# A change to a kernel

A Trainium2 kernel in Tile. Each change is traced through the code before it is run; then its result is given, and at the end why.

## The inputs

From the reference program:

~~~python
kernel_name = 'mk_xattn_ffn_d4_seqx_r4_221e99'
~~~

The reference program's inputs, by name, type and shape:

~~~text
x: float32 [16, 256, 256]
ctx_1024: float32 [16, 256, 256]
L0_xattn_w_q: float32 [256, 256]
L0_xattn_w_k: float32 [256, 256]
L0_xattn_w_v: float32 [256, 256]
L0_xattn_w_o: float32 [256, 256]
L0_xattn_b_q: float32 [256]
L0_xattn_b_k: float32 [256]
L0_xattn_b_v: float32 [256]
L0_xattn_b_o: float32 [256]
L0_ffn_w_gate: float32 [1024, 256]
L0_ffn_w_up: float32 [1024, 256]
L0_ffn_w_down: float32 [256, 1024]
L1_xattn_igate_kernel: float32 [768, 4]
L1_xattn_igate_bias: float32 [4]
L1_xattn_fgate_kernel: float32 [768, 4]
L1_xattn_fgate_bias: float32 [4]
L1_xattn_outnorm_scale: float32 [256]
L1_ffn_W: float32 [256, 256]
L1_ffn_Wp: float32 [64, 256]
L1_ffn_bp: float32 [64]
L1_ffn_sim: float32 [64, 4]
L1_ffn_temp: float32 [1]
L1_ffn_Wd0: float32 [1, 256]
L1_ffn_Wu0: float32 [256, 1]
L1_ffn_Wd1: float32 [2, 256]
L1_ffn_Wu1: float32 [256, 2]
L1_ffn_Wd2: float32 [4, 256]
L1_ffn_Wu2: float32 [256, 4]
L1_ffn_Wd3: float32 [8, 256]
L1_ffn_Wu3: float32 [256, 8]
L2_xattn_ln_gamma: float32 [256]
L2_xattn_ln_beta: float32 [256]
L2_xattn_w_q: float32 [256, 1024]
L2_xattn_w_kv: float32 [256, 2048]
L2_xattn_w_out: float32 [1024, 256]
L2_xattn_b_out: float32 [256]
L2_xattn_gate: float32 [1]
L2_ffn_clip_x: float32 [1]
L2_ffn_clip_down: float32 [1]
L2_ffn_w_gate: float32 [704, 256]
L2_ffn_w_up: float32 [704, 256]
L2_ffn_w_down: float32 [256, 704]
L3_xattn_Wq: float32 [256, 256]
L3_xattn_Wk: float32 [256, 256]
L3_xattn_Wv: float32 [256, 256]
L3_xattn_Wo: float32 [256, 256]
L3_ffn_W1: float32 [8, 256, 1024]
L3_ffn_b1: float32 [8, 1024]
L3_ffn_W2: float32 [8, 1024, 256]
L3_ffn_b2: float32 [8, 256]
L3_ffn_Wg: float32 [256, 8]
L3_ffn_bg: float32 [8]
~~~

## The kernel

This version passes the check below. Parts that the changes do not touch are left out, as marked.

~~~python
import math
from contextlib import ExitStack
import concourse.bass as bass
import concourse.tile as tile
from concourse import mybir
from concourse.masks import make_identity
from concourse._compat import with_exitstack
F32 = mybir.dt.float32
BF16 = mybir.dt.bfloat16
I32 = mybir.dt.int32
AF = mybir.ActivationFunctionType
ALU = mybir.AluOpType
AX = mybir.AxisListType
PSUM = bass.MemoryType.PSUM
P = 128
B = 16
S = 256
D = 256
NT = B * S // P
MAGIC = 1.5 * 2.0**23
# ... lines 21 to 27 stand in the diff
    "w_l1a": [("gk", 128, (6, 8)), ("gb", 128, (8,)), ("os", 128, (256,))],
    "w_l1f": [
        ("sim", 64, (4,)), ("bp", 64, (1,)), ("temp", 128, (1,)), ("wp", 128, (2, 64)),
        ("wd", 128, (2, 15)), ("wu", 15, (256,)), ("w", 128, (2, 256)),
    ],
    "w_l2a": [
        ("gamma", 128, (2,)), ("beta", 128, (2,)), ("gate", 128, (1,)), ("bo", 128, (256,)),
        ("wq", 128, (2, 1024)), ("wk", 128, (2, 1024)), ("wv", 128, (2, 1024)), ("wo", 128, (8, 256)),
    ],
    "w_l2f": [
        ("cx", 128, (1,)), ("cd", 128, (1,)),
# ... lines 39 to 45 stand in the diff
def _width(spec):
    return sum(math.prod(s) for _, _, s in spec)
@with_exitstack
def kernel_body(ctx: ExitStack, tc: tile.TileContext, a: dict, out: bass.AP):
    nc = tc.nc
    x_v = a["x"].rearrange("(b t p) d -> b p t d", t=2, p=P)
    out_v = out.rearrange("(b t p) d -> b p t d", t=2, p=P)
    ctx_v = a["ctx"].rearrange("(b t p) d -> b p t d", t=2, p=P)
    ctxT_v = a["ctxT"]
    const = ctx.enter_context(tc.tile_pool(name="const", bufs=1))
    xp = ctx.enter_context(tc.tile_pool(name="x", bufs=1))
    stat = ctx.enter_context(tc.tile_pool(name="stat", bufs=2))
    ident = const.tile([P, P], F32, name="ident")
    make_identity(nc, ident)
    ident_h = const.tile([P, P], BF16, name="ident_h")
    nc.vector.tensor_copy(ident_h, ident)
    ones = const.tile([P, P], F32, name="ones")
    nc.gpsimd.memset(ones, 1.0)
    eps5 = const.tile([P, 1], F32, name="eps5")
# ... lines 65 to 67 left out
    X = [xp.tile([P, 2, D], F32, name=f"x{b}") for b in range(B)]
    for b in range(B):
        nc.sync.dma_start(X[b], x_v[b])
    def pool(stack, name, bufs, space=None):
        kw = {} if space is None else {"space": space}
        return stack.enter_context(tc.tile_pool(name=name, bufs=bufs, reuse_waits="tile", **kw))
# ... lines 74 to 76 left out
        for name, parts, shape in SPECS[key]:
# ... lines 78 to 85 left out
    def new_stats():
        return stat.tile([P, NT, 2], F32, tag="mv", name="mv")
    def tile_stats(mv, i, src):
        st = stat.tile([P, 6], F32, tag="bn", name="bn", bufs=4)
        nc.vector.bn_stats(out=st, in_=src)
        nc.vector.bn_aggr(out=mv[:, i, :], in_=st)
    def batch_stats(mv, b):
        for t in range(2):
            tile_stats(mv, 2 * b + t, X[b][:, t, :])
    def inv_std(mv):
        r = stat.tile([P, NT], F32, tag="rstd", name="rstd")
        nc.scalar.activation(r, mv[:, :, 1], AF.Sqrt, bias=eps5)
        nc.vector.reciprocal(r, r)
        return r
    def normalize(dst, src, mv, r, i):
        nc.vector.tensor_scalar(dst, src, mv[:, i, 0:1], r[:, i : i + 1], ALU.subtract, ALU.mult)
    def normalized_T(b, mv, r, wk, ps, dst, dst_off=0):
        xn = wk.tile([P, 2, D], F32, tag="xn", name="xn")
        for t in range(2):
            normalize(xn[:, t, :], X[b][:, t, :], mv, r, 2 * b + t)
        pt = ps.tile([P, 2, S], F32, tag="misc", name="xnT_ps")
        for c in range(2):
            for t in range(2):
                nc.tensor.transpose(pt[:, c, t * P : (t + 1) * P], xn[:, t, c * P : (c + 1) * P], ident)
        nc.scalar.copy(dst[:, :, dst_off : dst_off + S], pt)
    mv = new_stats()
    for b in range(B):
        batch_stats(mv, b)
    def bcast_max(col, wk, ps):
        t1 = ps.tile([1, P], F32, tag="misc", name="gm_ps")
        nc.tensor.transpose(t1, col, ident)
        m1 = wk.tile([1, 1], F32, tag="gm1", name="gm1")
        nc.vector.tensor_reduce(m1, t1, AX.X, ALU.max)
        t2 = ps.tile([P, 1], F32, tag="misc", name="gmb_ps")
        nc.tensor.matmul(t2, lhsT=ones[0:1, :], rhs=m1, start=True, stop=True)
# ... lines 121 to 179 stand in the diff
                                nc.tensor.matmul(
                                    pp[:, g, :],
                                    lhsT=wt[:, c, (g0 + g) * P : (g0 + g + 1) * P],
                                    rhs=src[:, c, :],
# ... lines 184 to 340 stand in the diff
        with ExitStack() as st:
            qp = pool(st, "l0fq", 1)
            ps = pool(st, "l0fps", 2, PSUM)
            wq = {
                "wg": qp.tile([P, 2, 1024], BF16, name="l0g"),
                "wu": qp.tile([P, 2, 1024], BF16, name="l0u"),
                "wd": qp.tile([P, 8, 256], BF16, name="l0d"),
# ... lines 348 to 350 left out
            for j, n in enumerate(("wg", "wu", "wd")):
                nc.vector.tensor_reduce(tot[:, j : j + 1], w[n], AX.XY, ALU.add, apply_absolute_value=True)
            pt = ps.tile([P, 3], F32, tag="ht", name="tot_ps", bufs=1)
            nc.tensor.matmul(pt, lhsT=ones, rhs=tot, start=True, stop=True)
            nc.vector.tensor_scalar(deq, pt, 1.0 / (1024 * 256), 1e-5, ALU.mult, ALU.max)
            sc = qp.tile([P, 3], F32, name="l0sc")
# ... lines 357 to 362 left out
            def quantize(dst, src, tagc, eng):
# ... lines 364 to 366 left out
                step = wk.tile([P, 1], F32, tag=f"st{tagc}", name="step")
# ... lines 368 to 375 left out
            def enter(i):
                b, t = divmod(i, 2)
                xn = wk.tile([P, D], F32, tag="xn", name="xn")
                normalize(xn, X[b][:, t, :], mv, rstd, i)
                xq = wk.tile([P, D], BF16, tag="xq", name="xq")
                step = quantize(xq, xn, "x", nc.vector)
                gs = wk.tile([P, 2], F32, tag="gs", name="gs", bufs=3)
                nc.vector.tensor_scalar(gs, deq[:, 0:2], step, None, ALU.mult)
                pt = ps.tile([P, 2, P], BF16, tag="xt", name="xqT_ps", bufs=1)
# ... lines 385 to 430 left out
        new = new_stats()
        rstd = inv_std(mv)
# ... lines 433 to 489 left out
                pF = ps.tile([P, 2, 64], F32, tag="misc", name="F_ps")
# ... lines 491 to 495 left out
                pA = ps.tile([64, 2, P], F32, tag="misc", name="aT_ps")
# ... lines 497 to 501 left out
                pM = ps.tile([P, 2, 64], F32, tag="misc", name="M_ps")
# ... lines 503 to 535 left out
                def weigh(b, h):
                    e, v = made.pop((b, h)), va[b]
                    if h == 0:
                        accs[b] = [ps.tile([P, 4, 65], F32, tag=f"acc{t}", name=f"acc{t}_ps") for t in range(2)]
                    a0, a1 = accs[b]
                    nc.tensor.matmul(a0[:, h, :], lhsT=e[:, 0:128], rhs=v[:, 0, h, :], start=True, stop=True)
                    nc.tensor.matmul(a1[:, h, :], lhsT=e[:, 128:256], rhs=v[:, 0, h, :], start=True, stop=False)
                    nc.tensor.matmul(a1[:, h, :], lhsT=e[:, 256:384], rhs=v[:, 1, h, :], start=False, stop=True)
                    if h == 3:
                        del va[b]
                        epilogue(b)
# ... lines 547 to 623 left out
    def l1_ffn(mv):
        new = new_stats()
        rstd = inv_std(mv)
        with ExitStack() as st:
# ... lines 628 to 634 left out
            pn = ps.tile([64, 4], F32, tag="misc", name="sim_ps")
# ... lines 636 to 646 left out
            for b in range(B):
# ... lines 648 to 657 left out
                pr = ps.tile([P, 2, 20], F32, tag="r", name="r_ps")
# ... lines 659 to 686 left out
            for b in range(B):
                pt = ps.tile([15, 2, P], F32, tag="r", name="rdT_ps")
# ... lines 689 to 692 left out
                po = ps.tile([P, 2, D], F32, tag="misc", name="out_ps")
                for t in range(2):
                    for c in range(2):
                        nc.tensor.matmul(
                            po[:, t, :], lhsT=xT[b][:, c, t * P : (t + 1) * P], rhs=w["w"][:, c, :], start=(c == 0), stop=False
                        )
                    nc.tensor.matmul(po[:, t, :], lhsT=rdT[:, t, :], rhs=w["wu"], start=False, stop=True)
                nc.vector.tensor_tensor(X[b], po, X[b], ALU.add)
                batch_stats(new, b)
        return new
    def l2_attn(mv, w):
        with ExitStack() as st:
            wp = pool(st, "l2at", 1)
# ... lines 706 to 714 stand in the diff
        nc.gpsimd.tensor_scalar(dst, tmp, -MAGIC, 1.0, ALU.add, ALU.mult)
    def l2_ffn(mv, w):
        new = new_stats()
        rstd = inv_std(mv)
        I = 704
        NC = 6
        psz = [P] * 5 + [64]
        with ExitStack() as st:
            qp = pool(st, "l2fq", 1)
            wk = pool(st, "l2fwk", 2)
            ps = pool(st, "l2fps", 2, PSUM)
# ... lines 726 to 744 left out
            for wt, step, name in ((wgT, stepg, "wg"), (wuT, stepu, "wu")):
                for lo, hi, np_ in ((0, 5, P), (5, 6, 64)):
                    inv = weight_steps(step[:np_, lo:hi], w[name][:np_, lo:hi, :], np_)
                    for c in range(lo, hi):
                        q = wk.tile([P, D], BF16, tag="wq", name="wqr", bufs=4)
                        round_clip(q[:np_], w[name][:np_, c, :], inv[:np_, c - lo : c - lo + 1], w[name][:np_, c, :])
                        pt = ps.tile([P, 2, P], BF16, tag="misc", name="wT_ps")
# ... lines 752 to 756 left out
            for t in range(2):
                q = wk.tile([P, I], BF16, tag="wqd", name="wqd")
                round_clip(q, w["wd"][:, t, :], inv[:, t : t + 1], w["wd"][:, t, :])
                pt = ps.tile([P, NC, P], BF16, tag="misc", name="wdT_ps")
# ... lines 761 to 764 left out
            pd = ps.tile([P, 2, P], F32, tag="misc", name="sd_ps")
# ... lines 766 to 779 left out
                xn = wk.tile([P, D], F32, tag="xn", name="xn")
# ... lines 781 to 796 left out
            for tb in range(NB):
                pt = ps.tile([P, 2, 512], BF16, tag="misc", name="xqT_ps")
                for j in range(4):
                    i = 4 * tb + j
                    b, t = divmod(i, 2)
                    xn = wk.tile([P, D], F32, tag="xn", name="xn")
# ... lines 803 to 829 left out
            for tb in range(NB):
# ... lines 831 to 835 left out
                for b in (2 * tb, 2 * tb + 1):
                    pd = ps.tile([P, 2, D], F32, tag="d", name="d_ps")
                    for t in range(2):
                        cols = slice(((2 * b + t) % 4) * P, ((2 * b + t) % 4 + 1) * P)
# ... lines 840 to 842 left out
                            )
                    y = wk.tile([P, 2, D], F32, tag="y", name="y")
                    nc.vector.tensor_tensor(y, pd, sdb.unsqueeze(1).to_broadcast([P, 2, D]), ALU.mult)
                    nc.gpsimd.tensor_tensor(X[b], X[b], y, ALU.add)
                    batch_stats(new, b)
        return new
# ... lines 849 to 855 stand in the diff
        N = B * S
        TT = 256
        NTILE = 2 * N // TT + NE - 1
        NH = NTILE * TT // P
        with ExitStack() as st:
            big = pool(st, "l3big", 1)
            wk = pool(st, "l3wk", 2)
            dram = pool(st, "l3dram", 1, bass.MemoryType.DRAM)
            w = load_pack(big, "w_l3f")
            rev = countdown(big, NE, "rev8")
            xs = dram.tile([N + P, D], F32, name="xs")
            acc = dram.tile([N + P, D], F32, name="acc")
# ... lines 868 to 894 left out
            with ExitStack() as s1:
                ps = pool(s1, "l3ps", 2, PSUM)
                for b in range(B):
                    xn = wk.tile([P, 2, D], F32, tag="xn", name="xn", bufs=3)
# ... lines 899 to 901 left out
                    pt = ps.tile([P, 2, S], F32, tag="misc", name="xnT_ps")
# ... lines 903 to 933 left out
                pc = ps.tile([P, 2, NT * NE], F32, tag="misc", name="count_ps")
# ... lines 935 to 942 left out
                before = big.tile([P, NE, NT], F32, name="before")
# ... lines 944 to 946 left out
                tiles = big.tile([P, NE], F32, name="tiles")
# ... lines 948 to 960 left out
                slot = big.tile([P, 2, NT], F32, name="slot")
# ... lines 962 to 984 left out
                CH = 8
                for k0 in range(0, 2 * NT, CH):
                    c, i0 = divmod(k0, NT)
                    row = wk.tile([P, CH, P], F32, tag="row", name="row")
# ... lines 989 to 1001 left out
                    col = wk.tile([P, CH, 2, NH], F32, tag="col", name="col")
# ... lines 1003 to 1017 left out
                spare = wk.tile([P, 1], F32, tag="spare", name="spare")
# ... lines 1019 to 1031 left out
                    pb = ps.tile([P, 2, D], F32, tag="misc", name="b2_ps")
# ... lines 1033 to 1129 left out
        mv = l0_attn(mv, wa)
        mv = l0_ffn(mv, wf)
    mv = l1_attn(mv)
    with ExitStack() as st:
        wf = load_pack(pool(st, "l2fw", 1), "w_l2f")
        with ExitStack() as st2:
            wa = load_pack(pool(st2, "l2aw", 1), "w_l2a")
            mv = l1_ffn(mv)
            mv = l2_attn(mv, wa)
        mv = l2_ffn(mv, wf)
    mv = l3_attn(mv)
    l3_ffn(mv)
def _arrays(i):
    import numpy as np
# ... lines 1144 to 1154 stand in the diff
        return np.broadcast_to(v.reshape(1, -1), (P, v.size))
    def padded(w, n):
        z = np.zeros((n,) + w.shape[1:], w.dtype)
        z[: w.shape[0]] = w
        return z
    f = lambda k: np.asarray(i[k])
# ... lines 1161 to 1168 stand in the diff
        "w_l0f": dict(
            wg=chunks(f("L0_ffn_w_gate").T), wu=chunks(f("L0_ffn_w_up").T), wd=chunks(f("L0_ffn_w_down").T)
        ),
        "w_l1a": dict(
            gk=chunks(np.concatenate([f("L1_xattn_igate_kernel"), f("L1_xattn_fgate_kernel")], axis=1)),
            gb=rows(np.concatenate([f("L1_xattn_igate_bias"), f("L1_xattn_fgate_bias")])),
            os=rows(f("L1_xattn_outnorm_scale")),
        ),
        "w_l1f": dict(
            sim=f("L1_ffn_sim"), bp=f("L1_ffn_bp").reshape(64, 1), temp=rows(f("L1_ffn_temp")),
            wp=chunks(f("L1_ffn_Wp").T),
            wd=chunks(np.concatenate([f(f"L1_ffn_Wd{j}") for j in range(4)], axis=0).T),
            wu=np.concatenate([f(f"L1_ffn_Wu{j}") for j in range(4)], axis=1).T,
            w=chunks(f("L1_ffn_W").T),
        ),
        "w_l2a": dict(
            gamma=f("L2_xattn_ln_gamma").reshape(2, P).T, beta=f("L2_xattn_ln_beta").reshape(2, P).T,
            gate=rows(f("L2_xattn_gate")), bo=rows(f("L2_xattn_b_out")),
            wq=chunks(f("L2_xattn_w_q")), wk=chunks(kv[:, :1024]), wv=chunks(kv[:, 1024:]),
            wo=chunks(f("L2_xattn_w_out")),
        ),
        "w_l2f": dict(
            cx=rows(f("L2_ffn_clip_x")), cd=rows(f("L2_ffn_clip_down")),
            wg=chunks(padded(f("L2_ffn_w_gate"), 768)), wu=chunks(padded(f("L2_ffn_w_up"), 768)),
# ... lines 1193 to 1199 stand in the diff
            wg=chunks(f("L3_ffn_Wg")), bg=rows(f("L3_ffn_bg")), b2=f("L3_ffn_b2"),
        ),
    }
    ctx = f("ctx_1024")
    out = {
        "x": f("x").reshape(B * S, D),
        "ctx": ctx.reshape(B * S, D),
        "ctxT": ctx.reshape(B, S, 2, P).transpose(0, 3, 2, 1),
        "w1": np.concatenate(
            [
                f("L3_ffn_W1").reshape(8, 2, P, 1024).transpose(0, 2, 1, 3).reshape(8 * P, 2048),
# ... lines 1211 to 1219 left out
        for name, np_, shape in spec:
# ... lines 1221 to 1238 left out
~~~

## The check

Each version is built for the chip and then run in the instruction-level simulator with its race detector on. The run must end, and the outputs must be finite and agree with the reference within bounds. A version can fail by a data race, a semaphore race, a deadlock, NaN or inf, wrong values, a read of memory that it has not written, or a refusal by the build. The simulator fills memory that was never written with NaN and refuses most reads of bytes that still belong to an earlier tile. Tile gives a tile its slot at its first write; tiles of one tag take their slots in the order in which the code first writes them, while other ready work may be reordered; a deadlock over slots is found when the kernel is built.

## Change 1, to the kernel above

~~~diff
--- before.py
+++ after.py
@@ -21,7 +21,7 @@
 NEG = -1.0e30
 SPECS = {
     "w_l0a": [
-        ("wq", 128, (2, 512)), ("wk", 128, (2, 512)), ("bq", 128, (4,)), ("bk", 128, (4,)),
+        ("wq", 128, (2, 256)), ("wk", 128, (2, 256)), ("bq", 128, (2,)), ("bk", 128, (2,)),
         ("wv", 128, (2, 256)), ("bv", 128, (256,)), ("wo", 128, (2, 256)), ("bo", 128, (256,)),
     ],
     "w_l0f": [("wg", 128, (2, 1024)), ("wu", 128, (2, 1024)), ("wd", 128, (8, 256))],
@@ -39,7 +39,7 @@
         ("wg", 128, (6, 256)), ("wu", 128, (6, 256)), ("wd", 128, (2, 704)),
     ],
     "w_l3a": [
-        ("wq", 128, (2, 512)), ("wk", 128, (2, 512)), ("wv", 128, (2, 256)), ("wo", 128, (2, 256)),
+        ("wq", 128, (2, 256)), ("wk", 128, (2, 256)), ("wv", 128, (2, 256)), ("wo", 128, (2, 256)),
     ],
     "w_l3f": [("wg", 128, (2, 8)), ("bg", 128, (8,)), ("b2", 8, (256,))],
 }
@@ -121,59 +121,52 @@
         m = wk.tile([P, 1], F32, tag="gmb", name="gmb")
         nc.vector.tensor_copy(m, t2)
         return m
-    def softmax_attention(tag, w, mv, dh, scale, q_bias=None, k_bias=None, v_bias=None, norm2=None, add_bias=None, out_gate=None):
-        slot = max(32, dh)
-        hpg = P // slot
-        G = 16 // hpg
-        hpa = 256 // dh
-        nv = 16 * dh
-        nacc = 16 // hpa
+    def wide_attention(w, mv, gamma, beta, add_bias, out_gate):
+        SCALE = 0.125
         new = new_stats()
         rstd = inv_std(mv)
         with ExitStack() as st:
-            wk = pool(st, f"{tag}wk", 2)
-            ps = pool(st, f"{tag}ps", 2, PSUM)
-            if norm2 is not None:
-                mv2 = stat.tile([P, NT, 2], F32, tag="mv2", name="mv2", bufs=1)
-                for b in range(B):
-                    for t in range(2):
-                        tmp = wk.tile([P, D], F32, tag="n1", name="n1")
-                        normalize(tmp, X[b][:, t, :], mv, rstd, 2 * b + t)
-                        tile_stats(mv2, 2 * b + t, tmp)
-                rstd2 = inv_std(mv2)
+            one = pool(st, "l2one", 1)
+            wk = pool(st, "l2wk", 2)
+            ps = pool(st, "l2ps", 2, PSUM)
+            scale2 = one.tile([P, NT], F32, name="scale2")
+            nc.vector.tensor_tensor(scale2, rstd, rstd, ALU.mult)
+            nc.vector.tensor_tensor(scale2, scale2, mv[:, :, 1], ALU.mult)
+            nc.scalar.activation(scale2, scale2, AF.Sqrt, bias=eps5)
+            nc.vector.reciprocal(scale2, scale2)
+            nc.vector.tensor_tensor(scale2, scale2, rstd, ALU.mult)
+            i64 = ident.rearrange("p (a b) -> p a b", b=64)
+            col = one.tile([P, 1], F32, name="mcol")
+            nc.vector.tensor_reduce(col, i64[:, :, 0:3], AX.XY, ALU.add)
+            minus = one.tile([P, P], BF16, name="minus")
+            nc.vector.tensor_scalar(minus, col.to_broadcast([P, P]), -1.0, None, ALU.mult)
+            tops = [one.tile([P, 2, 2, 64], BF16, name=f"tops{i}") for i in range(2)]
+            for t in tops:
+                nc.gpsimd.memset(t, 0.0)
             state = {}
             def prologue(b):
                 cT = wk.tile([P, 2, S], F32, tag="cT", name="cT", bufs=3)
                 nc.sync.dma_start(cT, ctxT_v[b])
                 xT = wk.tile([P, 2, S], F32, tag="xT", name="xT")
-                if norm2 is None:
-                    normalized_T(b, mv, rstd, wk, ps, xT)
-                else:
-                    gamma, beta = norm2
-                    xn = wk.tile([P, 2, D], F32, tag="xn", name="xn")
+                xn = wk.tile([P, 2, D], F32, tag="xn", name="xn")
+                for t in range(2):
+                    i = 2 * b + t
+                    normalize(xn[:, t, :], X[b][:, t, :], mv, scale2, i)
+                pt = ps.tile([P, 2, S], F32, tag="misc", name="xnT_ps")
+                for c in range(2):
                     for t in range(2):
-                        i = 2 * b + t
-                        normalize(xn[:, t, :], X[b][:, t, :], mv, rstd, i)
-                        normalize(xn[:, t, :], xn[:, t, :], mv2, rstd2, i)
-                    pt = ps.tile([P, 2, S], F32, tag="misc", name="xnT_ps")
-                    for c in range(2):
-                        for t in range(2):
-                            nc.tensor.transpose(pt[:, c, t * P : (t + 1) * P], xn[:, t, c * P : (c + 1) * P], ident)
-                    for c in range(2):
-                        nc.vector.tensor_scalar(
-                            xT[:, c, :], pt[:, c, :], gamma[:, c : c + 1], beta[:, c : c + 1], ALU.mult, ALU.add
-                        )
-                if add_bias is not None:
-                    for t in range(2):
-                        nc.gpsimd.tensor_tensor(X[b][:, t, :], X[b][:, t, :], add_bias, ALU.add)
+                        nc.tensor.transpose(pt[:, c, t * P : (t + 1) * P], xn[:, t, c * P : (c + 1) * P], ident)
+                for c in range(2):
+                    nc.vector.tensor_scalar(
+                        xT[:, c, :], pt[:, c, :], gamma[:, c : c + 1], beta[:, c : c + 1], ALU.mult, ALU.add
+                    )
+                for t in range(2):
+                    nc.gpsimd.tensor_tensor(X[b][:, t, :], X[b][:, t, :], add_bias, ALU.add)
                 yield
-                qT = wk.tile([P, G, S], F32, tag="qT", name="qT")
-                kT = wk.tile([P, G, S], F32, tag="kT", name="kT")
-                for dst, wt, src, bias, sc in (
-                    (kT, w["wk"], cT, k_bias, None),
-                    (qT, w["wq"], xT, q_bias, scale),
-                ):
-                    for g0 in range(0, G, 2):
+                q = wk.tile([P, 8, S], F32, tag="q", name="q")
+                k = wk.tile([P, 8, S], F32, tag="k", name="k")
+                for dst, wt, src, sc in ((k, w["wk"], cT, 1.0), (q, w["wq"], xT, SCALE)):
+                    for g0 in range(0, 8, 2):
                         pp = ps.tile([P, 2, S], F32, tag="misc", name="qk_ps")
                         for g in range(2):
                             for c in range(2):
@@ -184,157 +177,394 @@
                                     start=(c == 0),
                                     stop=(c == 1),
                                 )
-                        if bias is not None:
-                            for g in range(2):
-                                bb = bias[:, g0 + g : g0 + g + 1]
-                                nc.vector.tensor_scalar(dst[:, g0 + g, :], pp[:, g, :], bb, 1.0 if sc is None else sc, ALU.add, ALU.mult)
-                        elif sc is not None:
-                            nc.scalar.mul(dst[:, g0 : g0 + 2, :], pp, sc)
-                        else:
-                            nc.scalar.copy(dst[:, g0 : g0 + 2, :], pp)
+                        nc.scalar.mul(dst[:, g0 : g0 + 2, :], pp, sc)
                         yield
-                v = wk.tile([P, 2, nv], F32, tag="v", name="v")
-                nn = min(nv, 512)
-                per = 512 // nn
-                for k0 in range(0, 2, per):
-                    for n0 in range(0, nv, nn):
-                        pv = ps.tile([P, per, nn], F32, tag="misc", name="v_ps")
-                        for k in range(per):
-                            for c in range(2):
-                                nc.tensor.matmul(
-                                    pv[:, k, :],
-                                    lhsT=cT[:, c, (k0 + k) * P : (k0 + k + 1) * P],
-                                    rhs=w["wv"][:, c, n0 : n0 + nn],
-                                    start=(c == 0),
-                                    stop=(c == 1),
-                                )
-                        dst = v[:, k0 : k0 + per, n0 : n0 + nn]
-                        if v_bias is not None:
-                            nc.vector.tensor_tensor(dst, pv, v_bias.unsqueeze(1).to_broadcast([P, per, nn]), ALU.add)
-                        else:
-                            nc.scalar.copy(dst, pv)
+                v = wk.tile([P, 2, 1024], F32, tag="v", name="v")
+                for t in range(2):
+                    for n0 in range(0, 1024, 512):
+                        pv = ps.tile([P, 512], F32, tag="misc", name="v_ps")
+                        for c in range(2):
+                            nc.tensor.matmul(
+                                pv,
+                                lhsT=cT[:, c, t * P : (t + 1) * P],
+                                rhs=w["wv"][:, c, n0 : n0 + 512],
+                                start=(c == 0),
+                                stop=(c == 1),
+                            )
+                        nc.scalar.copy(v[:, t, n0 : n0 + 512], pv)
                         yield
-                o = wk.tile([P, 2, nv], F32, tag="o", name="o")
-                rs = wk.tile([P, 2, 16], F32, tag="rs", name="rs")
-                state[b] = dict(qT=qT, kT=kT, v=v, o=o, rs=rs)
-            def scores(b, h):
+                oT = wk.tile([P, 8, S], F32, tag="oT", name="oT")
+                state[b] = dict(q=q, k=k, v=v, oT=oT)
+            def scores(n):
+                b, g = divmod(n, 8)
                 s = state[b]
-                g, r0 = h // hpg, (h % hpg) * slot
-                sp = ps.tile([P, 2, S], F32, tag="s", name="s_ps")
+                sp = [ps.tile([P, 2, S], F32, tag="s", name="s_ps") for _ in range(2)]
                 for t in range(2):
+                    for j in range(2):
+                        rows = slice(64 * j, 64 * j + 64)
+                        nc.tensor.matmul(
+                            sp[j][:, t, :],
+                            lhsT=s["q"][rows, g, t * P : (t + 1) * P],
+                            rhs=s["k"][rows, g, :],
+                            start=True,
+                            stop=True,
+                        )
+                top = wk.tile([P, 2, 2], F32, tag="top", name="top", bufs=3)
+                for j in range(2):
+                    nc.vector.tensor_reduce(top[:, :, j], sp[j], AX.X, ALU.max)
+                parts = tops[n % 2]
+                rest = wk.tile([P, 2, 2], F32, tag="rest", name="rest", bufs=3)
+                nc.gpsimd.tensor_copy(parts[:, :, :, 0], top)
+                nc.gpsimd.tensor_tensor(rest, top, parts[:, :, :, 0], ALU.subtract)
+                nc.gpsimd.tensor_copy(parts[:, :, :, 1], rest)
+                nc.gpsimd.tensor_tensor(parts[:, :, :, 2], rest, parts[:, :, :, 1], ALU.subtract)
+            def top_rows(n):
+                pt = ps.tile([P, S], BF16, tag="misc", name="top_ps")
+                for t in range(2):
+                    nc.tensor.transpose(pt[:, t * P : (t + 1) * P], tops[n % 2][:, t].rearrange("p j x -> p (j x)"), ident_h)
+                mT = wk.tile([P, S], BF16, tag="mT", name="mT", bufs=3)
+                nc.scalar.copy(mT, pt)
+                state[n // 8]["m", n % 8] = mT
+            def flipped(n):
+                b, g = divmod(n, 8)
+                s = state[b]
+                mT = s.pop(("m", g))
+                tp = [ps.tile([P, 2, S], F32, tag="t", name="t_ps") for _ in range(2)]
+                for j in range(2):
+                    rows = slice(64 * j, 64 * j + 64)
                     nc.tensor.matmul(
-                        sp[:, t, :],
-                        lhsT=s["qT"][r0 : r0 + slot, g, t * P : (t + 1) * P],
-                        rhs=s["kT"][r0 : r0 + slot, g, :],
+                        tp[j],
+                        lhsT=minus[rows, :],
+                        rhs=mT[rows, :].unsqueeze(1).to_broadcast([64, 2, S]),
                         start=True,
-                        stop=True,
+                        stop=False,
                     )
-                nm = wk.tile([P, 2], F32, tag="nm", name="nm", bufs=4)
-                nc.vector.tensor_reduce(nm, sp, AX.X, ALU.max, negate=True)
-                e = wk.tile([P, 2, S], F32, tag="e", name="e", bufs=4)
-                for t in range(2):
-                    nc.scalar.activation(
-                        e[:, t, :], sp[:, t, :], AF.Exp, bias=nm[:, t : t + 1], accum_out=s["rs"][:, t, h : h + 1]
-                    )
-                s["e", h] = e
-            def flip(b, h):
+                for k in range(2):
+                    for j in range(2):
+                        rows = slice(64 * j, 64 * j + 64)
+                        nc.tensor.matmul(
+                            tp[j][:, k, :],
+                            lhsT=s["k"][rows, g, k * P : (k + 1) * P],
+                            rhs=s["q"][rows, g, :],
+                            start=False,
+                            stop=(k == 1),
+                        )
+                for j in range(2):
+                    e = wk.tile([P, 2, S], F32, tag="e", name="e", bufs=6)
+                    nc.scalar.activation(e, tp[j], AF.Exp)
+                    es = wk.tile([P, S], F32, tag="es", name="es", bufs=6)
+                    nc.gpsimd.tensor_tensor(es, e[:, 0, :], e[:, 1, :], ALU.add)
+                    s["e", g, j] = e, es
+            def weigh(n):
+                b, g = divmod(n, 8)
                 s = state[b]
-                e = s.pop(("e", h))
-                pt = ps.tile([P, 2, S], F32, tag="pt", name="pt_ps")
+                es = [s.pop(("e", g, j)) for j in range(2)]
+                acc = ps.tile([P, 2, S], F32, tag="acc", name="acc_ps")
                 for k in range(2):
-                    for t in range(2):
-                        nc.tensor.transpose(pt[:, k, t * P : (t + 1) * P], e[:, t, k * P : (k + 1) * P], ident)
-                eT = wk.tile([P, 2, S], F32, tag="eT", name="eT", bufs=4)
-                nc.vector.tensor_copy(eT, pt)
-                s["eT", h] = eT
-            def weigh(b, h):
-                s = state[b]
-                eT = s.pop(("eT", h))
-                hh = h % hpa
-                if hh == 0:
-                    s["acc"] = ps.tile([P, 2, hpa, dh], F32, tag="acc", name="acc_ps")
-                acc = s["acc"]
-                for t in range(2):
-                    for k in range(2):
+                    for j in range(2):
                         nc.tensor.matmul(
-                            acc[:, t, hh, :],
-                            lhsT=eT[:, k, t * P : (t + 1) * P],
-                            rhs=s["v"][:, k, h * dh : (h + 1) * dh],
+                            acc[64 * j : 64 * j + 64, 0, :],
+                            lhsT=s["v"][:, k, (2 * g + j) * 64 : (2 * g + j + 1) * 64],
+                            rhs=es[j][0][:, k, :],
                             start=(k == 0),
                             stop=(k == 1),
                         )
-                if hh == hpa - 1:
-                    h0 = h - hpa + 1
-                    ri = wk.tile([P, 2, hpa], F32, tag="ri", name="ri")
-                    nc.vector.reciprocal(ri, s["rs"][:, :, h0 : h + 1])
-                    for t in range(2):
-                        nc.vector.tensor_tensor(
-                            s["o"][:, t, h0 * dh : (h + 1) * dh].rearrange("p (h d) -> p h d", h=hpa),
-                            acc[:, t],
-                            ri[:, t, :].unsqueeze(2).to_broadcast([P, hpa, dh]),
-                            ALU.mult,
-                        )
-                if h == 15:
+                for j in range(2):
+                    nc.tensor.matmul(
+                        acc[64 * j : 64 * j + 64, 1, :], lhsT=ones[:, 0:64], rhs=es[j][1], start=True, stop=True
+                    )
+                r = wk.tile([P, S], F32, tag="r", name="r")
+                nc.vector.reciprocal(r, acc[:, 1, :])
+                nc.vector.tensor_tensor(s["oT"][:, g, :], acc[:, 0, :], r, ALU.mult)
+                if g == 7:
                     tasks.append(epilogue(b))
             def epilogue(b):
-                o = state.pop(b)["o"]
                 yield
-                nch = nv // P
-                oT = wk.tile([P, nch, S], F32, tag="oT", name="oT")
-                for c0 in range(0, nch, 2):
-                    pt = ps.tile([P, 2, S], F32, tag="misc", name="oT_ps")
-                    for c in range(2):
-                        for t in range(2):
-                            nc.tensor.transpose(
-                                pt[:, c, t * P : (t + 1) * P], o[:, t, (c0 + c) * P : (c0 + c + 1) * P], ident
-                            )
-                    nc.scalar.copy(oT[:, c0 : c0 + 2, :], pt)
-                    yield
+                s = state.pop(b)
                 po = ps.tile([P, 2, D], F32, tag="misc", name="out_ps")
                 for t in range(2):
-                    for c in range(nch):
+                    for c in range(8):
                         nc.tensor.matmul(
                             po[:, t, :],
-                            lhsT=oT[:, c, t * P : (t + 1) * P],
+                            lhsT=s["oT"][:, c, t * P : (t + 1) * P],
                             rhs=w["wo"][:, c, :],
                             start=(c == 0),
-                            stop=(c == nch - 1),
+                            stop=(c == 7),
                         )
-                if out_gate is None:
-                    nc.vector.tensor_tensor(X[b], po, X[b], ALU.add)
+                    if t == 0:
+                        yield
+                nc.vector.scalar_tensor_tensor(X[b], po, out_gate, X[b], ALU.mult, ALU.add)
+                batch_stats(new, b)
+            tasks = []
+            def step():
+                if tasks and next(tasks[0], tasks) is tasks:
+                    tasks.pop(0)
+            tasks.append(prologue(0))
+            while tasks:
+                step()
+            pairs = 8 * B
+            for i in range(pairs + 4):
+                if i < pairs:
+                    while i // 8 not in state:
+                        step()
+                    scores(i)
+                if 0 <= i - 1 < pairs:
+                    top_rows(i - 1)
+                if 0 <= i - 2 < pairs:
+                    flipped(i - 2)
+                step()
+                if 0 <= i - 3 < pairs:
+                    weigh(i - 3)
+                if i % 8 == 2 and i // 8 + 1 < B:
+                    tasks.append(prologue(i // 8 + 1))
+                step()
+                step()
+            while tasks:
+                step()
+        return new
+    def narrow_attention(tag, w, mv, q_bias=None, k_bias=None, v_bias=None, add_bias=None):
+        SCALE = 0.25
+        new = new_stats()
+        rstd = inv_std(mv)
+        with ExitStack() as st:
+            one = pool(st, f"{tag}one", 1)
+            wk = pool(st, f"{tag}wk", 2)
+            ps = pool(st, f"{tag}ps", 2, PSUM)
+            i32 = ident.rearrange("p (a b) -> p a b", b=32)
+            mask, spare, spread, q_mul, q_add, k_add = [], [], [], [], [], []
+            block = one.tile([P, 4], F32, name="block")
+            nc.vector.tensor_reduce(block, i32, AX.X, ALU.add)
+            for par in range(2):
+                m = one.tile([P, 1], F32, name=f"mask{par}")
+                nc.vector.tensor_reduce(m, i32[:, :, 16 * par : 16 * par + 16], AX.XY, ALU.add)
+                s = one.tile([P, 1], F32, name=f"spare{par}")
+                nc.vector.tensor_reduce(s, i32[:, :, 16 - 16 * par], AX.X, ALU.add)
+                r = one.tile([P, 4, 32], F32, name=f"spread{par}")
+                nc.gpsimd.memset(r, 0.0)
+                nc.vector.tensor_scalar(
+                    r[:, :, 16 * par : 16 * par + 16], block.unsqueeze(2).to_broadcast([P, 4, 16]), s, None, ALU.mult
+                )
+                qm = one.tile([P, 1], F32, name=f"qmul{par}")
+                nc.vector.tensor_scalar(qm, m, SCALE, None, ALU.mult)
+                ka = one.tile([P, 2], F32, name=f"kadd{par}")
+                if k_bias is None:
+                    nc.vector.tensor_scalar(ka[:, 0:1], s, -1.0, None, ALU.mult)
+                    nc.vector.tensor_copy(ka[:, 1:2], ka[:, 0:1])
                 else:
-                    nc.vector.scalar_tensor_tensor(X[b], po, out_gate, X[b], ALU.mult, ALU.add)
+                    nc.vector.tensor_scalar(ka, k_bias, m, s, ALU.mult, ALU.subtract)
+                qa = one.tile([P, 2], F32, name=f"qadd{par}")
+                if q_bias is None:
+                    nc.gpsimd.memset(qa, 0.0)
+                else:
+                    nc.vector.tensor_scalar(qa, q_bias, qm, None, ALU.mult)
+                mask.append(m)
+                spare.append(s)
+                spread.append(r.rearrange("p a b -> p (a b)"))
+                q_mul.append(qm)
+                q_add.append(qa)
+                k_add.append(ka)
+            tops = [[one.tile([P, 2, P], F32, name=f"top{par}{i}") for i in range(2)] for par in range(2)]
+            vals = [one.tile([P, 2, 8, 48], F32, name=f"vals{i}") for i in range(3)]
+            for t in tops[0] + tops[1] + vals:
+                nc.gpsimd.memset(t, 0.0)
+            for t in vals:
+                nc.gpsimd.memset(t[:, :, :, 16:17], 1.0)
+            state = {}
+            def prologue(b):
+                cT = wk.tile([P, 2, S], F32, tag="cT", name="cT", bufs=3)
+                nc.sync.dma_start(cT, ctxT_v[b])
+                xT = wk.tile([P, 2, S], F32, tag="xT", name="xT")
+                normalized_T(b, mv, rstd, wk, ps, xT)
+                if add_bias is not None:
+                    for t in range(2):
+                        nc.gpsimd.tensor_tensor(X[b][:, t, :], X[b][:, t, :], add_bias, ALU.add)
+                yield
+                q = [wk.tile([P, 2, S], F32, tag=f"q{par}", name="q", bufs=3) for par in range(2)]
+                k = [wk.tile([P, 2, S], F32, tag=f"k{par}", name="k", bufs=3) for par in range(2)]
+                for dst, wt, s_, mul, add, bias in (
+                    (k, w["wk"], cT, mask, k_add, k_bias),
+                    (q, w["wq"], xT, q_mul, q_add, q_bias),
+                ):
+                    pp = ps.tile([P, 2, S], F32, tag="misc", name="qk_ps")
+                    for g in range(2):
+                        for c in range(2):
+                            nc.tensor.matmul(
+                                pp[:, g, :],
+                                lhsT=wt[:, c, g * P : (g + 1) * P],
+                                rhs=s_[:, c, :],
+                                start=(c == 0),
+                                stop=(c == 1),
+                            )
+                    for par in range(2):
+                        if dst is q and par == 1:
+                            for g in range(2):
+                                nc.vector.tensor_scalar(
+                                    dst[par][:, g, :], pp[:, g, :], mul[par], add[par][:, g : g + 1], ALU.mult, ALU.add
+                                )
+                        elif bias is None:
+                            nc.scalar.activation(dst[par], pp, AF.Identity, scale=mul[par], bias=add[par][:, 0:1])
+                        else:
+                            for g in range(2):
+                                nc.scalar.activation(
+                                    dst[par][:, g, :], pp[:, g, :], AF.Identity, scale=mul[par], bias=add[par][:, g : g + 1]
+                                )
+                    yield
+                v = vals[b % 3]
+                pv = ps.tile([P, 2, D], F32, tag="misc", name="v_ps")
+                for t in range(2):
+                    for c in range(2):
+                        nc.tensor.matmul(
+                            pv[:, t, :],
+                            lhsT=cT[:, c, t * P : (t + 1) * P],
+                            rhs=w["wv"][:, c, :],
+                            start=(c == 0),
+                            stop=(c == 1),
+                        )
+                for par in range(2):
+                    d_ = v[:, :, :, 32 * par : 32 * par + 16].rearrange("p t h d -> p (t h) d")
+                    s_ = pv.rearrange("p t (h x) -> p (t h) x", x=32)[:, :, 16 * par : 16 * par + 16]
+                    if v_bias is None:
+                        nc.scalar.copy(d_, s_)
+                    else:
+                        for t in range(2):
+                            vb = v_bias.rearrange("p (h x) -> p h x", x=32)[:, :, 16 * par : 16 * par + 16]
+                            nc.vector.tensor_tensor(
+                                d_[:, 8 * t : 8 * t + 8, :], s_[:, 8 * t : 8 * t + 8, :], vb, ALU.add
+                            )
+                yield
+                oT = wk.tile([P, 2, S], F32, tag="oT", name="oT", bufs=3)
+                state[b] = dict(q=q, k=k, v=v, oT=oT)
+            def score_mms(n, half):
+                b, quad = divmod(n, 4)
+                s, g, par = state[b], quad // 2, quad % 2
+                made = []
+                for j in (2 * half, 2 * half + 1):
+                    rows = slice(32 * j, 32 * j + 32)
+                    sp = ps.tile([P, 2, S], F32, tag="s", name="s_ps", bufs=3)
+                    mms = [
+                        (sp[:, t, :], s["q"][par][rows, g, t * P : (t + 1) * P], s["k"][par][rows, g, :]) for t in range(2)
+                    ]
+                    made.append((j, sp, mms))
+                return made
+            def maxima(n, made):
+                par = n % 2
+                top = tops[par][(n // 2) % 2]
+                for j, sp, _ in made:
+                    col = 32 * j + 16 - 16 * par
+                    nc.vector.tensor_reduce(top[:, :, col], sp, AX.X, ALU.max)
+            def top_rows(n):
+                b, quad = divmod(n, 4)
+                s, g, par = state[b], quad // 2, quad % 2
+                top = tops[par][(n // 2) % 2]
+                pt = ps.tile([P, S], F32, tag="misc", name="top_ps")
+                for t in range(2):
+                    nc.tensor.transpose(pt[:, t * P : (t + 1) * P], top[:, t, :], ident)
+                qq = s["q"][par][:, g, :]
+                nc.vector.tensor_tensor(qq, qq, pt, ALU.add)
+            def flipped_mms(n, half):
+                b, quad = divmod(n, 4)
+                s, g, par = state[b], quad // 2, quad % 2
+                made = []
+                for j in (2 * half, 2 * half + 1):
+                    rows = slice(32 * j, 32 * j + 32)
+                    tp = ps.tile([P, 2, S], F32, tag="t", name="t_ps", bufs=2)
+                    mms = [
+                        (tp[:, k, :], s["k"][par][rows, g, k * P : (k + 1) * P], s["q"][par][rows, g, :]) for k in range(2)
+                    ]
+                    made.append((j, tp, mms))
+                return made
+            def exps(n, made):
+                for j, tp, _ in made:
+                    e = wk.tile([P, 2, S], F32, tag="e", name="e", bufs=8)
+                    nc.scalar.activation(e, tp, AF.Exp)
+                    state[n // 4]["e", n % 4, j] = e
+            def weigh(n):
+                b, quad = divmod(n, 4)
+                s, g, par = state[b], quad // 2, quad % 2
+                if par == 0:
+                    s["acc"] = ps.tile([P, 2, S], F32, tag="acc", name="acc_ps", bufs=1)
+                acc = s["acc"]
+                es = [s.pop(("e", quad, j)) for j in range(4)]
+                for k in range(2):
+                    for j in range(4):
+                        nc.tensor.matmul(
+                            acc[32 * j : 32 * j + 32, par, :],
+                            lhsT=s["v"][:, k, 4 * g + j, 16 * par : 16 * par + 32],
+                            rhs=es[j][:, k, :],
+                            start=(k == 0),
+                            stop=(k == 1),
+                        )
+                o = wk.tile([P, S], F32, tag=f"o{par}", name="o", bufs=3)
+                nc.scalar.copy(o, acc[:, par, :])
+                s["o", par] = o
+                if par == 1:
+                    tasks.append(settle(b, g, [s.pop(("o", i)) for i in range(2)]))
+            def settle(b, g, o):
+                s = state[b]
+                yield
+                pr = ps.tile([P, S], F32, tag="misc", name="sum_ps")
+                for par in range(2):
+                    nc.tensor.matmul(pr, lhsT=spread[par], rhs=o[par], start=(par == 0), stop=(par == 1))
+                u = wk.tile([P, S], F32, tag="u", name="u")
+                nc.gpsimd.tensor_scalar(u, o[0], mask[0], 1.0, ALU.mult, ALU.mult)
+                r = wk.tile([P, S], F32, tag="r", name="r")
+                nc.vector.reciprocal(r, pr)
+                nc.vector.scalar_tensor_tensor(u, o[1], mask[1], u, ALU.mult, ALU.add)
+                nc.vector.tensor_tensor(s["oT"][:, g, :], u, r, ALU.mult)
+                if g == 0:
+                    return
+                yield
+                po = ps.tile([P, 2, D], F32, tag="misc", name="out_ps")
+                for t in range(2):
+                    for c in range(2):
+                        nc.tensor.matmul(
+                            po[:, t, :],
+                            lhsT=s["oT"][:, c, t * P : (t + 1) * P],
+                            rhs=w["wo"][:, c, :],
+                            start=(c == 0),
+                            stop=(c == 1),
+                        )
+                nc.vector.tensor_tensor(X[b], po, X[b], ALU.add)
                 batch_stats(new, b)
-            units = [(b, h) for b in range(B) for h in range(16)]
+                del state[b]
             tasks = []
-            def step(all_of_them=False):
-                while tasks:
-                    if next(tasks[0], tasks) is tasks:
-                        tasks.pop(0)
-                    elif not all_of_them:
-                        return
+            def step():
+                if tasks and next(tasks[0], tasks) is tasks:
+                    tasks.pop(0)
             tasks.append(prologue(0))
-            step(True)
-            n_parts = 2 * (G // 2) + max(1, nv // 256) + 2
-            for i in range(len(units) + 4):
-                if i < len(units):
-                    if i % 16 == 0:
-                        while units[i][0] not in state:
-                            step()
-                    scores(*units[i])
-                if 0 <= i - 2 < len(units):
-                    flip(*units[i - 2])
-                if 0 <= i - 4 < len(units):
-                    weigh(*units[i - 4])
-                if i % 16 == max(0, 14 - n_parts) and i // 16 + 1 < B:
-                    tasks.append(prologue(i // 16 + 1))
+            while tasks:
                 step()
-            step(True)
+            LAG = 5
+            halves = 8 * B
+            for i in range(halves + 16):
+                made, flipped = [], []
+                if i < halves:
+                    while i // 8 not in state:
+                        step()
+                    made = score_mms(i // 2, i % 2)
+                if 0 <= i - LAG < halves:
+                    flipped = flipped_mms((i - LAG) // 2, (i - LAG) % 2)
+                lists = [m for pair in zip(made, flipped) for m in pair] if made and flipped else made + flipped
+                for t in range(2):
+                    for _, _, mms in lists:
+                        out_, l_, r_ = mms[t]
+                        nc.tensor.matmul(out_, lhsT=l_, rhs=r_, start=True, stop=True)
+                if made:
+                    maxima(i // 2, made)
+                if flipped:
+                    exps((i - LAG) // 2, flipped)
+                if i % 2 == 1 and 0 <= (i - 3) // 2 < halves // 2 and i >= 3:
+                    top_rows((i - 3) // 2)
+                if i % 2 == 0 and 0 <= (i - 8) // 2 < halves // 2 and i >= 8:
+                    weigh((i - 8) // 2)
+                if i % 8 == 1 and i // 8 + 1 < B:
+                    tasks.append(prologue(i // 8 + 1))
+                step()
+            while tasks:
+                step()
         return new
     def l0_attn(mv, w):
-        return softmax_attention(
-            "l0a", w, mv, 16, 0.25, q_bias=w["bq"], k_bias=w["bk"], v_bias=w["bv"], add_bias=w["bo"]
-        )
+        return narrow_attention("l0a", w, mv, q_bias=w["bq"], k_bias=w["bk"], v_bias=w["bv"], add_bias=w["bo"])
     def l0_ffn(mv, w):
         new = new_stats()
         rstd = inv_std(mv)
@@ -706,9 +936,7 @@
             tg = wp.tile([P, 1], F32, name="tg")
             nc.scalar.activation(tg, w["gate"], AF.Tanh)
             nc.vector.tensor_scalar(w["bo"], w["bo"], tg, None, ALU.mult)
-            return softmax_attention(
-                "l2a", w, mv, 64, 0.125, norm2=(w["gamma"], w["beta"]), add_bias=w["bo"], out_gate=tg
-            )
+            return wide_attention(w, mv, w["gamma"], w["beta"], w["bo"], tg)
     def round_clip(dst, src, inv, tmp):
         nc.vector.tensor_scalar(tmp, src, inv, 127.0, ALU.mult, ALU.min)
         nc.vector.tensor_scalar(tmp, tmp, -128.0, MAGIC, ALU.max, ALU.add)
@@ -849,7 +1077,7 @@
     def l3_attn(mv):
         with ExitStack() as st:
             w = load_pack(pool(st, "l3aw", 1), "w_l3a")
-            return softmax_attention("l3a", w, mv, 16, 0.25)
+            return narrow_attention("l3a", w, mv)
     def l3_ffn(mv):
         rstd = inv_std(mv)
         NE = 8
@@ -1144,11 +1372,6 @@
     def chunks(w):
         k, n = w.shape
         return w.reshape(k // P, P, n).transpose(1, 0, 2)
-    def slots(w):
-        z = np.zeros((16, 32) + w.shape[1:], w.dtype)
-        z[:, :16] = w.reshape((16, 16) + w.shape[1:])
-        z = z.reshape((512,) + w.shape[1:])
-        return z.T if z.ndim == 2 else z
     def by_head(w):
         return w.reshape((16, 16) + w.shape[1:]).swapaxes(0, 1).reshape(w.shape)
     def rows(v):
@@ -1161,8 +1384,8 @@
     kv = f("L2_xattn_w_kv")
     parts = {
         "w_l0a": dict(
-            wq=chunks(slots(f("L0_xattn_w_q"))), wk=chunks(slots(f("L0_xattn_w_k"))),
-            bq=slots(f("L0_xattn_b_q")).reshape(4, P).T, bk=slots(f("L0_xattn_b_k")).reshape(4, P).T,
+            wq=chunks(f("L0_xattn_w_q").T), wk=chunks(f("L0_xattn_w_k").T),
+            bq=f("L0_xattn_b_q").reshape(2, P).T, bk=f("L0_xattn_b_k").reshape(2, P).T,
             wv=chunks(f("L0_xattn_w_v").T), bv=rows(f("L0_xattn_b_v")),
             wo=chunks(f("L0_xattn_w_o").T), bo=rows(f("L0_xattn_b_o")),
         ),
@@ -1193,7 +1416,7 @@
             wd=chunks(f("L2_ffn_w_down")),
         ),
         "w_l3a": dict(
-            wq=chunks(slots(by_head(f("L3_xattn_Wq")))), wk=chunks(slots(by_head(f("L3_xattn_Wk")))),
+            wq=chunks(by_head(f("L3_xattn_Wq")).T), wk=chunks(by_head(f("L3_xattn_Wk")).T),
             wv=chunks(by_head(f("L3_xattn_Wk")).T), wo=chunks(by_head(f("L3_xattn_Wo").T)),
         ),
         "w_l3f": dict(
~~~

### Trace

1. Hunks in order.
 - SPECS: `w_l0a` and `w_l3a` shrink `wq`/`wk` to (2, 256) and `bq`/`bk` to (2,).
 - `softmax_attention` is replaced by `wide_attention` (layer 2; pools l2one, l2wk, l2ps; PSUM tags misc, s, t, acc) and `narrow_attention` (layers 0 and 3; the same four tags; SBUF tiles `vals`, `tops`, `spread`, masks).
 - `l0_attn`, `l2_attn`, `l3_attn` call the new functions.
 - Host: `slots` is removed, and weights are packed at 256 columns.

2. Host layout. `slots` padded each 16-wide head to 32 rows. `chunks(f("L0_xattn_w_q").T)` gives [P, 2, 256], matching (2, 256); `reshape(2, P).T` gives [128, 2], matching (2,). Column 128g+32j+16par+d belongs to head 2(4g+j)+par. Printed callers of `slots` are all replaced. Agrees.

3. PSUM space. Wide: misc 2 + s 2 + t 2 + acc 2 = 8 banks, each tile at most [P, 2, 256] fp32 = 2 KiB. Narrow: misc 2 + s 3 + t 2 + acc 1 = 8. Exactly full, and no other PSUM pool is open around these calls in the printed lines.

4. SBUF. Narrow: q and k 24 KiB, e 16, vals 9, cT/oT/o 18, xT/xn 8, tops/u/r about 8: some 85 KiB. X is 32 KiB, and layer 0 weights about 8 plus 24 KiB. Wide: q, k, v, oT 64 KiB, e/es 18, the rest about 18, with weights of 32 KiB. Below about 208 KiB.

5. Wide norm. Is one factor equal to two normalisations? After the first, the mean is 0 and the variance is var·rstd². `scale2` = rstd / sqrt(var·rstd² + eps). The mean subtraction uses `mv`. Equal.

6. Wide maximum rows. `col` sums ident at columns 0..2 of each 64 block, so it is 1 on partitions 0-2 and 64-66; `minus` is -1 there. `parts[:, :, :, 0..2]` hold three bf16 pieces of the fp32 maximum; the other 61 columns are zero by memset. Transposed, rows 64j+0..2 of `mT` carry head j's pieces, so `minus[rows]` against `mT[rows]` yields -max[query] on every key partition, 512 columns, one bank. The transpose writes bf16 to a bf16 tile, unit step and even runs: legal.

7. Is the accumulation into `tp[j]` sound? The `minus` matmul has `start=True` over the bank and sets every bit. The K=64 products follow with `start=False` into k=0 and k=1, so they add. `stop` is only at k=1; the Trainium skill's PSUM page says the last flag has no effect. j=0 and j=1 are different banks, so the different row tiles never share one.

8. Wide `acc`. j=0 writes partitions 0-63 and j=1 64-127, i.e. separate quadrants, so interleaved starts over k do not clear each other. The later `start=True` into column block 1 clears bits after block 0 is complete; data stays, as the PSUM page says. K=128 throughout, so only column tiles differ.

9. Wide schedule. i=0: scores(0). i=1: scores(1), top_rows(0). i=2: flipped(0). i=3: flipped(1), weigh(0). `tops[n % 2]` is rewritten at n+2, after top_rows(n) at n+1. At weigh(n), e and es for n and n+1 are live: 4 of 6. prologue(b+1) is appended at i=8b+2, after weigh(8b-1) in the same trip, so q, k, v of b-1 have had their last use before reuse with 2 slots.

10. Could `po` held across a yield starve misc? At i=8b+2 epilogue(b-1) is queued before the prologue; the two steps end at `if t == 0: yield`. Next trip, top_rows takes the other misc slot and releases it by its copy, and the middle step finishes `po`. One foreign tile with two slots: no cycle. The prologue's 14 calls then fit by i=8b+7 (2+3+3+3+3).

11. Narrow masks. `mask[par]` is 1 on p%32 in the par half; `spare[par]` on p%32 = 16 (par 0) or 0 (par 1). k becomes k·mask + bias·mask - spare, so the spare row is -1. q is scale·(q+bias) on its half and 0 elsewhere. First scores are thus plain products over 32 rows. `top[:, :, 32j+16-16par]` transposes to the spare row, and `qq + pt` puts max there; the flipped product is score minus max. Other columns of `tops` are zero by memset.

12. Does q change too early? half 2n and 2n+1 score at i=2n and 2n+1, `top_rows(n)` runs at i=2n+3, flipped starts at i=2n+5. The tile's accesses carry the dependency. `tops[par][(n // 2) % 2]` returns at n+4, i=2n+8.

13. Narrow weigh. `vals` is [v0 16 | 1, zeros | v1 16]: slice 0:32 gives v then sum at row 16; 16:48 gives sum at row 0 then v at 16-31. The four outputs at 32j are one quadrant each, including 96, which the tensor engine page permits. par 0 and par 1 are separate column halves, complete in turn; par 1's start clears only bits. `spread` copies row 32j+16-16par to the 16 rows of its half, so `pr` is full and positive.

14. Narrow slots. weigh(n) at i=2n+8 consumes halves exp'd at 2n+5 and 2n+6; by then halves up to 2n+3 are written: 8 e tiles of 8. Tight but exact. s writes 2 of 3, t 2 of 2, both read in the same trip.

15. Task backlog: 5+2+3=10 calls per 8 trips, one step each. At i=8b the forced loop finishes prologue(b), leaving settle(b-2, 0) and settle(b-2, 1). settle(b-1, 0) thus reads its o at i=8b+9; o0 was written at 8b, 8b+4, 8b+8, and the fourth write is at 8b+12. Three slots suffice; settle(b-1, 1) reads at 8b+11, before 8b+16. FIFO keeps `del state[b]` after settle(b, 0).

16. Ends and operands. Last weigh n=63 at i=134 < 144, last flipped half 127 at 132. GpSimd touches only SBUF, such as `u`, `es`, `rest`, X. VectorE takes one PSUM tensor each time. `vals[b % 3]` returns three batches later, after its last weigh.

17. Weighing. Riskiest are the e ring at exactly 8 and the o ring under backlog; `bufs=8` and `bufs=3` close them by the counts above. The partial stop in `flipped` is a lesser doubt. No fault follows from the printed lines, so a pass is forecast.

Verdict before the run: it passes the check (chance of passing: 80 in 100).

### Result

The version passed the check. It also gave the right result on a Trainium2 chip.

## Why change 1 passed

A near version failed with a data race:

~~~text
PsumBankConflict: PSUM bank conflict (core 0): PE WRITE(t_ps_10159) and the earlier PE WRITE(t_ps_10159) both use PSUM bank 5, partitions 0-31, and nothing orders them: the earlier instruction is PE instruction #4781 and engine PE is only synchronized with PE instructions through #4769. PSUM collision: two Tensor Engine matmuls from different row tiles (stationary operands at SBUF partitions 0 and 64, tiling mode 64x128) write the same PSUM bank quadrant (partitions 0-127 and 0-127) without ordering. The PE array runs different row tiles of one tiling mode concurrently; on trn2 this is NRT error 1004 (PSUM_COLLISION) at 4 or more fp32 columns per matmul and silently wrong sums at 1-2 columns [cut]
~~~

From that version to this one:

~~~diff
--- before.py
+++ after.py
@@ -136,13 +136,10 @@
             nc.vector.reciprocal(scale2, scale2)
             nc.vector.tensor_tensor(scale2, scale2, rstd, ALU.mult)
-            i32 = ident.rearrange("p (a b) -> p a b", b=32)
-            minus = []
-            for j in range(2):
-                col = one.tile([64, 1], F32, name=f"mcol{j}")
-                nc.vector.tensor_reduce(col, i32[0:64, j, 0:3], AX.X, ALU.add)
-                m = one.tile([64, P], BF16, name=f"minus{j}")
-                nc.vector.tensor_scalar(m, col.to_broadcast([64, P]), -1.0, None, ALU.mult)
-                minus.append(m)
-            tops = [one.tile([P, 2, 2, 32], BF16, name=f"tops{i}") for i in range(2)]
+            i64 = ident.rearrange("p (a b) -> p a b", b=64)
+            col = one.tile([P, 1], F32, name="mcol")
+            nc.vector.tensor_reduce(col, i64[:, :, 0:3], AX.XY, ALU.add)
+            minus = one.tile([P, P], BF16, name="minus")
+            nc.vector.tensor_scalar(minus, col.to_broadcast([P, P]), -1.0, None, ALU.mult)
+            tops = [one.tile([P, 2, 2, 64], BF16, name=f"tops{i}") for i in range(2)]
             for t in tops:
                 nc.gpsimd.memset(t, 0.0)
@@ -223,8 +220,8 @@
                 nc.gpsimd.tensor_tensor(parts[:, :, :, 2], rest, parts[:, :, :, 1], ALU.subtract)
             def top_rows(n):
-                pt = ps.tile([64, S], BF16, tag="misc", name="top_ps")
+                pt = ps.tile([P, S], BF16, tag="misc", name="top_ps")
                 for t in range(2):
                     nc.tensor.transpose(pt[:, t * P : (t + 1) * P], tops[n % 2][:, t].rearrange("p j x -> p (j x)"), ident_h)
-                mT = wk.tile([64, S], BF16, tag="mT", name="mT", bufs=3)
+                mT = wk.tile([P, S], BF16, tag="mT", name="mT", bufs=3)
                 nc.scalar.copy(mT, pt)
                 state[n // 8]["m", n % 8] = mT
@@ -235,6 +232,11 @@
                 tp = [ps.tile([P, 2, S], F32, tag="t", name="t_ps") for _ in range(2)]
                 for j in range(2):
+                    rows = slice(64 * j, 64 * j + 64)
                     nc.tensor.matmul(
-                        tp[j], lhsT=minus[j], rhs=mT.unsqueeze(1).to_broadcast([64, 2, S]), start=True, stop=False
+                        tp[j],
+                        lhsT=minus[rows, :],
+                        rhs=mT[rows, :].unsqueeze(1).to_broadcast([64, 2, S]),
+                        start=True,
+                        stop=False,
                     )
                 for k in range(2):
~~~

The easiest place to break is `flipped`. Each bank `tp[j]` takes a `minus` matmul with `start=True` and then the key and query products with `start=False`. The operands of `minus` and of the products are 64 rows tall, so their start partition picks the row tile.

In this version `rows = slice(64 * j, 64 * j + 64)` cuts `minus[rows, :]` and `mT[rows, :]`, and the same slice cuts `s["k"]` and `s["q"]`. Every matmul into `tp[0]` sits at partition 0, and every one into `tp[1]` at 64. The 64-wide blocks of `tops`, the [P, P] `minus` and the [P, S] `mT` make this possible by placing head 1's maxima at rows 64 to 66.

The near version built `minus[j]` and `mT` with 64 rows from partition 0. For j = 1 the first matmul then sat at 0 and the products at 64, in one bank. The message reports exactly that: two writes of `t_ps_10159` with stationary operands at 0 and 64, unordered, in bank 5. That they belong to j = 1 is likely; in the code only j = 1 mixes the two.

The rule is stated by the message and by the Trainium skill's PSUM page: different row tiles must not write one bank and quadrant at the same time. This version's chip result was right; no chip run of the near one is shown.

The trace in hindsight. Steps 6 and 7 decided it, but incompletely. "j=0 and j=1 are different banks" holds in the near version too; what matters is that all matmuls into one `tp[j]` share its rows, which step 6 only implies with `minus[rows]`. Step 17 ranks the e and o rings riskiest instead.

False: step 1, "`bq`/`bk` to (2,)" for both packs; `w_l3a` has neither.
Step 4, weights "about 8"; 2,564 elements, 10,256 bytes at 4 each (`load_pack` is left out). Its "weights of 32 KiB" for the wide layer also omits `w_l2f`, whose pool stays open around `l2_attn`; the printed `wg`, `wu` and `wd` alone are 4,480 elements, 17,920 bytes at 4 each. The total still fits.
Step 15, "At i=8b the forced loop finishes prologue(b)"; for b = 1 to 3 it is already done (trips 5, 13, 23), and the settles of batches 0, 14 and 15 read o earlier than stated: settle(0, 0) at 15, not 17, and settle(0, 1) at 17, not 19. The three slots still suffice.

The result settles the partial `stop` and both ring doubts for this version.

To carry over. When a matmul of fewer than 128 contraction rows is added to an accumulation group, check that its operands start at the same partition as every other matmul of the same tiling mode into that bank and quadrant that nothing orders against it. Separate banks per head do not settle this.
